# A change to a kernel

A Trainium2 kernel in raw Bass. Each change is traced through the code before it is run; then its result is given, and at the end why.

## The inputs

From the reference program:

~~~python
kernel_name = 'mk_flamingo_gated_d1_seqx_r8_426a03'
~~~

The reference program's inputs, by name, type and shape:

~~~text
x: float32 [8, 128, 128]
ctx_1024: float32 [8, 128, 128]
fside_Bx1xSxS2_0: float32 [8, 1, 128, 128]
g_xattn: float32 [1]
g_ffn: float32 [1]
L0_xattn_Wq: float32 [1024, 128]
L0_xattn_Wk: float32 [1024, 128]
L0_xattn_Wv: float32 [1024, 128]
L0_xattn_Wo: float32 [128, 1024]
L0_ffn_shared_gate: float32 [256, 128]
L0_ffn_shared_up: float32 [256, 128]
L0_ffn_shared_down: float32 [128, 256]
L0_ffn_gate_w: float32 [8, 128, 256]
L0_ffn_up_w: float32 [8, 128, 256]
L0_ffn_down_w: float32 [8, 256, 128]
L0_ffn_router_w: float32 [8, 128]
L0_ffn_routing_bias: float32 [8]
~~~

## The kernel

This version passes the check below. Parts that the changes do not touch are left out, as marked.

~~~python
from contextlib import ExitStack
from itertools import islice
import concourse.bass as bass
from concourse import mybir
ALU = mybir.AluOpType
ACT = mybir.ActivationFunctionType
F32 = mybir.dt.float32
F32R = mybir.dt.float32r
I32 = mybir.dt.int32
AX = mybir.AxisListType.X
P = 128
B = 8
HEADS = 16
DK = 64
INNER = HEADS * DK
CHUNKS = INNER // P
PAIRS = B // 2
GROUPS = 2 * B
E_ROUTED = 8
EXPERTS = E_ROUTED + 1
I_FFN = 256
EPS = 1e-5
HUGE = 3.0e38
PROJ_USES = 6
XT_USES = 2
LN2_STEPS = 10
SEED = float(0x5EF759DF - (1 << 30))
NEWTON = 3
WARM_UP = 3
def build(nc, x, ctxT, mask, wqT, wkT, wvT, woT, gu, down, routerT, rows, ident, out):
    with ExitStack() as stack:
        def sb(name, shape, dt=F32):
            return stack.enter_context(nc.sbuf_tensor(name, shape, dt))
        def bank(name):
            return stack.enter_context(nc.psum_tensor(name, [P, 512], F32))
        def sem(name):
            return stack.enter_context(nc.semaphore(name))
# ... lines 38 to 40 left out
        tanh_g = sb("tanh_g", [P, 2])
# ... lines 42 to 45 left out
        router_sb = sb("router_sb", [P, E_ROUTED])
# ... lines 47 to 49 left out
        x_sb = sb("x_sb", [P, B, P])
# ... lines 51 to 71 left out
        xn2T = sb("xn2T", [P, B * P])
        xn2T_hi, xn2T_lo = sb("xn2T_hi", [P, B * P], F32R), sb("xn2T_lo", [P, B * P], F32R)
# ... lines 74 to 76 left out
        down_sb = [sb(f"down{i}", [P, 2, P]) for i in range(2)]
        silu_sb = sb("silu_sb", [P, 2, 512])
        h_sb = sb("h_sb", [P, 2, 2, 512])
# ... lines 80 to 82 left out
        w_all = sb("w_all", [P, EXPERTS, B])
        w_col = [sb(f"w_col{i}", [P, B]) for i in range(2)]
        s_bank = [bank("s_even"), bank("s_odd")]
        pt_bank = [bank("pt0"), bank("pt1")]
        proj_bank = {"q": bank("proj_q"), "k": bank("proj_k")}
        o_bank = bank("o_bank")
        misc = bank("misc")
        g_bank, u_bank = [s_bank[0], pt_bank[0]], [s_bank[1], pt_bank[1]]
        d_bank = [proj_bank["q"], proj_bank["k"]]
        in_x0, in_x, in_ctx0, in_ctx = sem("in_x0"), sem("in_x"), sem("in_ctx0"), sem("in_ctx")
        in_w = {n: [sem(f"in_w{n}0"), sem(f"in_w{n}1")] for n in "qkv"}
        in_wo, in_ident, in_rows, in_router = sem("in_wo"), sem("in_ident"), sem("in_rows"), sem("in_router")
        in_mask = [sem("in_mask0"), sem("in_mask1")]
        in_gu = [sem("in_gu0"), sem("in_gu1")]
        in_down = [sem("in_down0"), sem("in_down1")]
        out_sem = sem("out_sem")
        tanh_ready = sem("tanh_ready")
        whi_ready = {n: sem(f"w{n}hi_ready") for n in "qkv"}
        wlo_ready = {n: [sem(f"w{n}lo_ready{i}") for i in range(2)] for n in "qkv"}
# ... lines 102 to 105 left out
        xn2_ready = sem("xn2_ready")
        xthi_ready = sem("xthi_ready")
        cvhi_ready, cvlo_ready = sem("cvhi_ready"), sem("cvlo_ready")
        misc_done, misc_free = sem("misc_done"), sem("misc_free")
        warm_ready = sem("warm_ready")
        q_done, q_free = sem("q_done"), sem("q_free")
        k_done, k_free = sem("k_done"), sem("k_free")
        s_done, ttr_done = sem("s_done"), sem("ttr_done")
        exp_done, rinv_ready, norm_done = sem("exp_done"), sem("rinv_ready"), sem("norm_done")
        t_done = sem("t_done")
        pt0_free, pt1_free = sem("pt0_free"), sem("pt1_free")
        o_done, ot_ready = sem("o_done"), sem("ot_ready")
        xn2t_ready, xn2hi_ready = sem("xn2t_ready"), sem("xn2hi_ready")
        carrier_ready = sem("carrier_ready")
        guhi_ready, gulo_ready = sem("guhi_ready"), sem("gulo_ready")
        gu_done, silu_done, h_done = sem("gu_done"), sem("silu_done"), sem("h_done")
        d_done, acc_done = sem("d_done"), sem("acc_done")
        wcol_ready = sem("wcol_ready")
        r_done, z_ready, ez_ready = sem("r_done"), sem("z_ready"), sem("ez_ready")
        route_step, shared_ready = sem("route_step"), sem("shared_ready")
        block = stack.enter_context(nc.Block())
        @block.sync
        def _(sp):
            def load_w(name, src, half):
                cols = slice(half * 512, (half + 1) * 512)
                sp.dma_start(w_raw[name][:, cols], src[:, cols]).then_inc(in_w[name][half], 16)
            load_w("k", wkT, 0)
            sp.dma_start(ctx_sb[:, 0:2 * P], ctxT[:, 0:2 * P]).then_inc(in_ctx0, 16)
            sp.dma_start(x_sb[:, 0:2, :], x[:, 0:2, :]).then_inc(in_x0, 16)
            load_w("k", wkT, 1)
            load_w("q", wqT, 0)
            load_w("q", wqT, 1)
            sp.dma_start(x_sb[:, 2:B, :], x[:, 2:B, :]).then_inc(in_x, 16)
            sp.dma_start(mask_sb[0][:], mask[0]).then_inc(in_mask[0], 16)
            load_w("v", wvT, 0)
            load_w("v", wvT, 1)
            sp.dma_start(ctx_sb[:, 2 * P:], ctxT[:, 2 * P:]).then_inc(in_ctx, 16)
            sp.dma_start(mask_sb[1][:], mask[1]).then_inc(in_mask[1], 16)
            sp.dma_start(wo_sb[:], woT).then_inc(in_wo, 16)
            sp.dma_start(router_sb[:], routerT).then_inc(in_router, 16)
            for e in range(2):
                sp.dma_start(gu_raw[e][:], gu[e]).then_inc(in_gu[e], 16)
                sp.dma_start(down_sb[e][:], down[e]).then_inc(in_down[e], 16)
            with sp.Fori(1, PAIRS) as p:
                for i in range(2):
                    sp.wait_ge(ttr_done, HEADS * (2 * p + i - 1))
                    sp.dma_start(mask_sb[i][:], mask[bass.ds(2 * p + i, 1)].rearrange("o q k -> (o q) k")).then_inc(in_mask[i], 16)
            def load_expert(e, i):
                sp.wait_ge(gulo_ready, e - 1)
                sp.dma_start(gu_raw[i][:], gu[bass.ds(e, 1)].rearrange("o h i -> (o h) i")).then_inc(in_gu[i], 16)
                sp.wait_ge(d_done, 2 * (e - 1))
                sp.dma_start(down_sb[i][:], down[bass.ds(e, 1)].rearrange("o i c h -> (o i) c h")).then_inc(in_down[i], 16)
            with sp.Fori(1, EXPERTS // 2) as q:
                load_expert(2 * q, 0)
                load_expert(2 * q + 1, 1)
            load_expert(EXPERTS - 1, 0)
            for half in range(2):
                sp.wait_ge(acc_done, 2 * (EXPERTS - 1) + half + 1)
                tiles = slice(half * B // 2, (half + 1) * B // 2)
                sp.dma_start(out[:, tiles, :], x_sb[:, tiles, :]).then_inc(out_sem, 16)
            sp.wait_ge(out_sem, 32)
        @block.tensor
        def _(pe):
            def three_pass(dst, a_hi, a_lo, b_hi, b_lo):
                pe.matmul(dst, a_hi, b_hi, start=True, stop=False)
                pe.matmul(dst, a_lo, b_hi, start=False, stop=False)
                return pe.matmul(dst, a_hi, b_lo, start=False, stop=True)
            def xn_transposes(batches, bank):
                for i, b in enumerate(batches):
                    mm = pe.transpose(bank[:, i * P:(i + 1) * P], xn[:, b, :], ident_sb[:])
                mm.then_inc(misc_done, 1)
            def project_unit(name, cols, u, at, done):
                hi, lo = (xT_hi, xT_lo) if name == "q" else (ck_hi, ck_lo)
                for c in (2 * u, 2 * u + 1):
                    w = slice(c * P, (c + 1) * P)
                    mm = three_pass(at[:, (c % 2) * 2 * P:(c % 2 + 1) * 2 * P], w_hi[name][:, w], w_lo[name][:, w],
                                    hi[:, cols], lo[:, cols])
                mm.then_inc(done, 1)
            def project(pair, u, name):
                free, done = (q_free, q_done) if name == "q" else (k_free, k_done)
                pe.wait_ge(free, PROJ_USES * pair + u)
                project_unit(name, bass.ds(pair * 2 * P, 2 * P), u, proj_bank[name], done)
            def project_v(pair, i):
                tok = slice(i * P, (i + 1) * P)
                pe.wait_ge(cvlo_ready, pair + 1)
                for half, (name, free, done) in enumerate((("q", q_free, q_done), ("k", k_free, k_done))):
                    pe.wait_ge(free, PROJ_USES * pair + 4 + i)
                    cols = slice(half * 512, (half + 1) * 512)
                    three_pass(proj_bank[name][:], cv_hi[:, tok], cv_lo[:, tok], w_hi["v"][:, cols],
                               w_lo["v"][:, cols]).then_inc(done, 1)
            def scores(g, pair, r, units=None):
                i, half = r // 2, r % 2
                q_units, k_units = units or (2 * half + 2, 2 * half + 2)
                pe.wait_ge(q_free, PROJ_USES * pair + q_units)
                pe.wait_ge(k_free, PROJ_USES * pair + k_units)
                if not (isinstance(g, int) and g == 0):
                    pe.wait_ge(ttr_done, 8 * g)
                for j in range(4):
                    for odd in range(2):
                        rows = slice(DK * odd, DK * (odd + 1))
                        mm = pe.matmul(s_bank[odd][:, j * P:(j + 1) * P], qT[rows, 4 * half + j, i * P:(i + 1) * P],
                                       kT[rows, 4 * half + j, i * P:(i + 1) * P], start=True, stop=True)
                mm.then_inc(s_done, 1)
            def transposes(g, r):
                for u, free in enumerate((pt0_free, pt1_free)):
                    pe.wait_ge(norm_done, 2 * g + u + 1)
                    if not (isinstance(g, int) and g == 0):
                        pe.wait_ge(free, g)
                    for j in range(4):
                        mm = pe.transpose(pt_bank[u][:, j * P:(j + 1) * P], probs[:, r, 4 * u + j, :], ident_sb[:])
                    mm.then_inc(t_done, 1)
            def values(g, pair, r):
                i, half = r // 2, r % 2
                pe.wait_ge(q_free, PROJ_USES * pair + 5 + i)
                pe.wait_ge(k_free, PROJ_USES * pair + 5 + i)
                pe.wait_ge(pt0_free, g + 1)
                pe.wait_ge(pt1_free, g + 1)
                if not (isinstance(g, int) and g == 0):
                    pe.wait_ge(ot_ready, g)
                for j in range(4):
                    for odd in range(2):
                        h = 8 * half + 2 * j + odd
                        mm = pe.matmul(o_bank[DK * odd:DK * (odd + 1), j * P:(j + 1) * P],
                                       v_sb[i][:, h * DK:(h + 1) * DK], probsT[:, half, 2 * j + odd, :],
                                       start=True, stop=True)
                mm.then_inc(o_done, 1)
            def out_project(b, use):
                pe.wait_ge(ot_ready, 2 * b + 2)
                pe.wait_ge(misc_free, use)
                for c in range(CHUNKS):
                    mm = pe.matmul(misc[:, 0:P], oT[:, c // 4, c % 4, :], wo_sb[:, c, :],
                                   start=(c == 0), stop=(c == CHUNKS - 1))
                mm.then_inc(misc_done, 1)
            def xn2_transposes(batches, use):
                pe.wait_ge(xn2_ready, batches[-1] + 1)
                pe.wait_ge(misc_free, use)
                xn_transposes(batches, misc)
            pe.wait_ge(warm_ready, 1)
            for _ in range(WARM_UP):
                pe.matmul(misc[:], warm[:, 0:P], warm[:], start=True, stop=True)
            first = slice(0, 2 * P)
            pe.wait_ge(cklo_ready, 1)
            pe.wait_ge(wlo_ready["k"][0], 1)
            project_unit("k", first, 0, proj_bank["k"], k_done)
            project_unit("k", first, 1, proj_bank["q"], q_done)
            pe.wait_ge(in_ident, 16)
            pe.wait_ge(xn_ready, 2)
            xn_transposes(range(2), misc)
            pe.wait_ge(wlo_ready["k"][1], 1)
            pe.wait_ge(k_free, 1)
            project_unit("k", first, 2, proj_bank["k"], k_done)
            pe.wait_ge(wlo_ready["q"][0], 1)
            pe.wait_ge(misc_free, 1)
            pe.wait_ge(q_free, 1)
            project_unit("q", first, 0, proj_bank["q"], q_done)
            pe.wait_ge(k_free, 2)
            project_unit("q", first, 1, proj_bank["k"], k_done)
            pe.wait_ge(q_free, 2)
            project_unit("k", first, 3, proj_bank["q"], q_done)
            pe.wait_ge(wlo_ready["q"][1], 1)
            pe.wait_ge(k_free, 3)
            project_unit("q", first, 2, proj_bank["k"], k_done)
            scores(0, 0, 0, units=(2, 3))
# ... lines 269 to 307 left out
                out_project(2 * p + 1, use + 1)
                scores(g + 6, p + 1, 2)
                project_v(p + 1, 1)
                values(g + 4, p + 1, 0)
            def gate_up(n, i, half, c):
                tok = slice(half * 512, (half + 1) * 512)
                for dst, at in ((g_bank[c], c * P), (u_bank[c], I_FFN + c * P)):
                    mm = three_pass(dst[:], gu_hi[i][:, at:at + P], gu_lo[i][:, at:at + P], xn2T_hi[:, tok], xn2T_lo[:, tok])
                mm.then_inc(gu_done, 1)
            def down_step(j, i, half):
                pe.wait_ge(h_done, 2 * j + 2)
                for t in range(4):
                    for c in range(2):
                        mm = pe.matmul(d_bank[half][:, t * P:(t + 1) * P], h_sb[:, half, c, t * P:(t + 1) * P],
                                       down_sb[i][:, c, :], start=(c == 0), stop=(c == 1))
                mm.then_inc(d_done, 1)
            last = PAIRS - 1
            use = XT_USES + B - 1
            transposes(13, 1)
            scores(15, last, 3)
            values(13, last, 1)
            xn2_transposes(range(4), use)
            transposes(14, 2)
            out_project(B - 2, use + 1)
            values(14, last, 2)
            transposes(15, 3)
            xn2_transposes(range(4, B - 1), use + 2)
            values(15, last, 3)
            pe.wait_ge(gulo_ready, 1)
            pe.wait_ge(ttr_done, 8 * GROUPS)
            gate_up(0, 0, 0, 0)
            out_project(B - 1, use + 3)
            gate_up(1, 0, 0, 1)
            pe.wait_ge(in_down[0], 16)
            down_step(0, 0, 0)
            xn2_transposes(range(B - 1, B), use + 4)
            pe.wait_ge(h_done, 1)
            pe.wait_ge(misc_free, use + 5)
            pe.wait_ge(in_router, 16)
            for t in range(B):
                mm = pe.matmul(misc[:, t * E_ROUTED:(t + 1) * E_ROUTED], xn2T[:, t * P:(t + 1) * P], router_sb[:],
                               start=True, stop=True)
            mm.then_inc(r_done, 1)
            gate_up(2, 0, 1, 0)
            pe.wait_ge(h_done, 2)
            gate_up(3, 0, 1, 1)
            with pe.Fori(0, E_ROUTED // 2) as q:
                for s in range(4):
                    j = 4 * q + 2 + s
                    i = (s // 2 + 1) % 2
                    if s % 2 == 0:
                        pe.wait_ge(gulo_ready, 2 * q + 2 + s // 2)
                    for c in range(2):
                        pe.wait_ge(h_done, 2 * j + c - 1)
                        gate_up(2 * j + c, i, s % 2, c)
                    if s % 2 == 1:
                        pe.wait_ge(in_down[i], 16 * (q + 1 if i else q + 2))
                    pe.wait_ge(acc_done, j - 1)
                    down_step(j - 1, i if s % 2 else 1 - i, 1 - s % 2)
            pe.wait_ge(acc_done, 2 * EXPERTS - 2)
            down_step(2 * EXPERTS - 1, 0, 1)
        @block.scalar
        def _(act):
            act.wait_ge(warm_ready, 1)
            act.activation(act_scratch[:], warm[:, 0:1], ACT.Exp)
            def split_hi(name, half):
                act.wait_ge(in_w[name][half], 16)
                cols = slice(half * 512, (half + 1) * 512)
                act.copy(w_hi[name][:, cols], w_raw[name][:, cols]).then_inc(whi_ready[name], 1)
            def xT_hi_part(n, batches, bank):
                act.wait_ge(misc_done, n)
                act.copy(xT_hi[:, batches[0] * P:(batches[-1] + 1) * P], bank[:, 0:len(batches) * P]).then_inc(xthi_ready, 1)
            def copy_q(pair, u):
                act.wait_ge(q_done, PROJ_USES * pair + u + 1)
                act.copy(qT[:, 2 * u:2 * u + 2, :].rearrange("p c t -> p (c t)"), proj_bank["q"][:]).then_inc(q_free, 1)
            def copy_v(pair, i):
                act.wait_ge(q_done, PROJ_USES * pair + 5 + i)
                act.copy(v_sb[i][:, 0:512], proj_bank["q"][:]).then_inc(q_free, 1)
            def exps(g, r, u):
                for l in range(4 * u, 4 * u + 4):
                    act.wait_ge(ttr_done, 8 * g + l + 1)
                    e = act.activation(probs[:, r, l, :], probs[:, r, l, :], ACT.Exp, bias=negmax[:, r, l:l + 1],
                                       scale=-1.0, accum_out=rowsum[:, r, l:l + 1])
                e.then_inc(exp_done, 1)
            def copy_pt(g, r):
                act.wait_ge(t_done, 2 * g + 1)
                act.copy(probsT[:, r % 2, 0:4, :].rearrange("p h q -> p (h q)"), pt_bank[0][:]).then_inc(pt0_free, 1)
            def copy_xn2T(batches, use):
                act.wait_ge(misc_done, use + 1)
                cols, n = slice(batches[0] * P, (batches[-1] + 1) * P), len(batches) * P
                act.copy(xn2T_hi[:, cols], misc[:, 0:n]).then_inc(xn2hi_ready, 1)
                act.copy(xn2T[:, cols], misc[:, 0:n]).then_inc(xn2t_ready, 1)
            split_hi("k", 0)
            act.wait_ge(in_ctx0, 16)
            act.copy(ck_hi[:, 0:2 * P], ctx_sb[:, 0:2 * P]).then_inc(ckhi_ready, 1)
            split_hi("k", 1)
            split_hi("q", 0)
            split_hi("q", 1)
            def copy_first(dst, u, n):
                act.wait_ge(q_done, n)
                act.copy(dst[:, 2 * u:2 * u + 2, :].rearrange("p c t -> p (c t)"), proj_bank["q"][:]).then_inc(q_free, 1)
            copy_first(kT, 1, 1)
            xT_hi_part(1, range(2), misc)
# ... lines 411 to 413 left out
            copy_first(kT, 3, 3)
            act.wait_ge(in_rows, 16)
            act.activation(tanh_g[:], gates, ACT.Tanh).then_inc(tanh_ready, 1)
            copy_first(qT, 3, 4)
            exps(0, 0, 0)
# ... lines 419 to 445 left out
                copy_pt(g + 4, 0)
                exps(g + 6, 2, 0)
                copy_v(p + 1, 1)
                exps(g + 6, 2, 1)
            def silu(n, c):
                act.wait_ge(gu_done, n + 1)
                act.activation(silu_sb[:, c, :], g_bank[c][:], ACT.Silu).then_inc(silu_done, 1)
            use = XT_USES + B - 1
            copy_pt(13, 1)
            exps(15, 3, 0)
            exps(15, 3, 1)
            copy_xn2T(range(4), use)
            copy_pt(14, 2)
            copy_pt(15, 3)
            copy_xn2T(range(4, B - 1), use + 2)
            silu(0, 0)
            silu(1, 1)
            copy_xn2T(range(B - 1, B), use + 4)
            silu(2, 0)
            silu(3, 1)
            act.wait_ge(z_ready, 1)
            act.activation(ez[:], z[:], ACT.Exp, scale=-1.0).then_inc(ez_ready, 1)
            with act.Fori(0, E_ROUTED // 2) as q:
                for s in range(4):
                    for c in range(2):
                        silu(8 * q + 4 + 2 * s + c, c)
        @block.vector
        def _(dve):
            def carry_wait(column):
                dve.memset(carrier[:, column:column + 1], 0.0)
            def norm1_steps(tiles, n):
                a, b = tiles[0], tiles[-1] + 1
                var, sq, y = half_var[:, a:b], square[:, a:b], rstd[:, a:b]
                for t in tiles:
                    dve.bn_stats(stats[:, t, :], x_sb[:, t, :]).then_inc(ln1_step, 1)
                    yield
                n += b - a
# ... lines 483 to 487 left out
                dve.wait_ge(ln1_step, n)
                dve.tensor_scalar(var, moments[:, a:b, 1], EPS, -0.5, ALU.add, ALU.mult).then_inc(ln1_step, 1)
                yield
                dve.wait_ge(ln1_step, n + 1)
                dve.tensor_scalar(y.bitcast(I32), var.bitcast(I32), -0.5, SEED, ALU.mult, ALU.add).then_inc(ln1_step, 1)
                yield
                n += 2
# ... lines 495 to 510 left out
            def split_lo(name, half):
                dve.wait_ge(whi_ready[name], half + 1)
                cols = slice(half * 512, (half + 1) * 512)
                dve.tensor_tensor(w_lo[name][:, cols], w_raw[name][:, cols], w_hi[name][:, cols].bitcast(F32),
                                  ALU.subtract).then_inc(wlo_ready[name][half], 1)
            def xT_lo_part(n, batches, bank):
                dve.wait_ge(xthi_ready, n)
                cols = slice(batches[0] * P, (batches[-1] + 1) * P)
                dve.tensor_tensor(xT_lo[:, cols], bank[:, 0:len(batches) * P], xT_hi[:, cols].bitcast(F32),
                                  ALU.subtract).then_inc(misc_free, 1)
            def copy_k(pair, u):
                dve.wait_ge(k_done, PROJ_USES * pair + u + 1)
                dve.tensor_copy(kT[:, 2 * u:2 * u + 2, :].rearrange("p c t -> p (c t)"), proj_bank["k"][:]).then_inc(k_free, 1)
            def copy_v(pair, i):
                dve.wait_ge(k_done, PROJ_USES * pair + 5 + i)
                dve.tensor_copy(v_sb[i][:, 512:], proj_bank["k"][:]).then_inc(k_free, 1)
            def mask_max(g, b2, r, between=iter(())):
                dve.wait_ge(s_done, g + 1)
                dve.wait_ge(in_mask[r // 2], 16 * (b2 + 1))
                carry_wait(0)
                for l in range(8):
                    dve.tensor_tensor_reduce(probs[:, r, l, :], s_bank[l % 2][:, (l // 2) * P:(l // 2 + 1) * P],
                                             mask_sb[r // 2][:], -1.0, HUGE, ALU.add, ALU.min,
                                             negmax[:, r, l:l + 1]).then_inc(ttr_done, 1)
                    next(between, None)
            def recips(g, r, quads=(0, 1)):
                for u in quads:
                    dve.wait_ge(exp_done, 2 * g + u + 1)
                    dve.reciprocal(rinv[:, r, 4 * u:4 * u + 4], rowsum[:, r, 4 * u:4 * u + 4]).then_inc(rinv_ready, 1)
            def copy_pt(g, r):
                dve.wait_ge(t_done, 2 * g + 2)
                dve.tensor_copy(probsT[:, r % 2, 4:8, :].rearrange("p h q -> p (h q)"), pt_bank[1][:]).then_inc(pt1_free, 1)
            def copy_o(g, r):
                dve.wait_ge(o_done, g + 1)
                dve.tensor_copy(oT[:, r % 2, :, :].rearrange("p c q -> p (c q)"), o_bank[:]).then_inc(ot_ready, 1)
            def x_of(b):
                return x_sb[:, bass.ds(b, 1), :].rearrange("p o d -> p (o d)")
            def add_attention(b, use):
                dve.wait_ge(misc_done, use + 1)
                dve.scalar_tensor_tensor(x_of(b), misc[:, 0:P], tanh_g[:, 0:1], x_of(b), ALU.mult, ALU.add).then_inc(misc_free, 1)
            def norm2_steps(b, use):
                n = LN2_STEPS * b
                dve.wait_ge(misc_free, use + 1)
                carry_wait(1)
                dve.bn_stats(stats2[:], x_of(b)).then_inc(ln2_step, 1)
                yield
                dve.wait_ge(ln2_step, n + 1)
                carry_wait(1)
                dve.bn_aggr(moments2[:], stats2[:]).then_inc(ln2_step, 1)
                yield
                dve.wait_ge(ln2_step, n + 2)
                dve.tensor_scalar(half_var2[:], moments2[:, 1:2], EPS, -0.5, ALU.add, ALU.mult).then_inc(ln2_step, 1)
                yield
                dve.wait_ge(ln2_step, n + 3)
                dve.tensor_scalar(rstd2[:].bitcast(I32), half_var2[:].bitcast(I32), -0.5, SEED, ALU.mult,
                                  ALU.add).then_inc(ln2_step, 1)
                yield
                for k in range(NEWTON):
                    dve.wait_ge(ln2_step, n + 4 + 2 * k)
                    dve.tensor_scalar(square2[:], rstd2[:], rstd2[:], half_var2[:], ALU.mult, ALU.mult).then_inc(ln2_step, 1)
                    yield
                    dve.wait_ge(ln2_step, n + 5 + 2 * k)
                    dve.scalar_tensor_tensor(rstd2[:], square2[:], 1.5, rstd2[:], ALU.add, ALU.mult).then_inc(ln2_step, 1)
                    yield
                dve.wait_ge(ln2_step, n + LN2_STEPS)
                xn_b = xn[:, bass.ds(b, 1), :].rearrange("p o d -> p (o d)")
                dve.tensor_scalar(xn_b, x_of(b), moments2[:, 0:1], rstd2[:], ALU.subtract, ALU.mult).then_inc(xn2_ready, 1)
                yield
            def run(steps, count):
                for _ in range(count):
                    next(steps, None)
            def finish(steps):
                for _ in steps:
                    pass
            def xn2T_lo_part(n, batches):
                dve.wait_ge(xn2hi_ready, n)
                dve.wait_ge(xn2t_ready, n)
                cols = slice(batches[0] * P, (batches[-1] + 1) * P)
                dve.tensor_tensor(xn2T_lo[:, cols], misc[:, 0:len(batches) * P], xn2T_hi[:, cols].bitcast(F32),
                                  ALU.subtract).then_inc(misc_free, 1)
            def copy_first(dst, u, n):
                dve.wait_ge(k_done, n)
                dve.tensor_copy(dst[:, 2 * u:2 * u + 2, :].rearrange("p c t -> p (c t)"), proj_bank["k"][:]).then_inc(k_free, 1)
            dve.memset(warm[:], 0.0).then_inc(warm_ready, 1)
            split_lo("k", 0)
            dve.wait_ge(ckhi_ready, 1)
            dve.tensor_tensor(ck_lo[:, 0:2 * P], ctx_sb[:, 0:2 * P], ck_hi[:, 0:2 * P].bitcast(F32),
                              ALU.subtract).then_inc(cklo_ready, 1)
# ... lines 599 to 627 left out
            with dve.Fori(0, PAIRS - 1) as p:
# ... lines 629 to 661 left out
                finish(steps)
            def hidden(n, half, c):
                dve.wait_ge(silu_done, n + 1)
                dve.tensor_tensor(h_sb[:, half, c, :], silu_sb[:, c, :], u_bank[c][:], ALU.mult).then_inc(h_done, 1)
            def column(e, i):
                dve.tensor_copy(w_col[i][:], w_all[:, bass.ds(e, 1), :].rearrange("p o t -> p (o t)")).then_inc(wcol_ready, 1)
            def add_expert(j, e, i, half):
                dve.wait_ge(d_done, j + 1)
                dve.wait_ge(wcol_ready, e + 1)
                if not (isinstance(j, int) and j < 2):
                    dve.wait_ge(acc_done, j - 1)
                for t in range(4):
                    tile = 4 * half + t
                    a = dve.scalar_tensor_tensor(x_sb[:, tile, :], d_bank[half][:, t * P:(t + 1) * P],
                                                 w_col[i][:, tile:tile + 1], x_sb[:, tile, :], ALU.mult, ALU.add)
                a.then_inc(acc_done, 1)
            use = XT_USES + B - 1
            copy_pt(13, 1)
            mask_max(15, PAIRS - 1, 3)
            copy_o(13, 1)
            recips(15, 3)
            xn2T_lo_part(1, range(4))
            copy_pt(14, 2)
            add_attention(B - 2, use + 1)
            steps = norm2_steps(B - 2, use + 1)
            run(steps, 2)
            copy_o(14, 2)
            run(steps, 4)
            finish(steps)
            copy_pt(15, 3)
            copy_o(15, 3)
            xn2T_lo_part(2, range(4, B - 1))
            dve.tensor_copy(w_all[:, 0, :], tanh_g[:, 1:2].to_broadcast([P, B])).then_inc(shared_ready, 1)
            dve.wait_ge(shared_ready, 1)
            column(0, 0)
            hidden(0, 0, 0)
            add_attention(B - 1, use + 3)
            steps = norm2_steps(B - 1, use + 3)
            run(steps, 8)
            hidden(1, 0, 1)
            finish(steps)
            xn2T_lo_part(3, range(B - 1, B))
            add_expert(0, 0, 0, 0)
            dve.wait_ge(in_rows, 16)
            dve.wait_ge(r_done, 1)
            dve.tensor_tensor(z[:], misc[:, 0:B * E_ROUTED].rearrange("p (t e) -> p t e", t=B),
                              bias_sb.unsqueeze(1).to_broadcast([P, B, E_ROUTED]), ALU.add).then_inc(z_ready, 1)
            hidden(2, 1, 0)
            hidden(3, 1, 1)
            def tiles(a):
                return a[:].unsqueeze(2).to_broadcast([P, B, E_ROUTED])
            def routing_steps():
                done = [0]
                def chained(instruction):
                    done[0] += 1
                    instruction.then_inc(route_step, 1)
                    return done[0]
                def first_of(values, top, hot):
                    yield chained(dve.tensor_reduce(top[:], values[:], AX, ALU.max))
                    yield chained(dve.tensor_tensor(cand[:], values[:], tiles(top), ALU.is_equal))
                    yield chained(dve.tensor_tensor(cand[:], cand[:], iota_sb.unsqueeze(1).to_broadcast([P, B, E_ROUTED]), ALU.mult))
                    yield chained(dve.tensor_reduce(first[:], cand[:], AX, ALU.min))
                    yield chained(dve.tensor_tensor(hot[:], cand[:], tiles(first), ALU.is_equal))
                yield chained(dve.tensor_scalar(den[:], ez[:], 1.0, None, ALU.add))
                yield chained(dve.reciprocal(prob[:], den[:]))
                yield from first_of(prob, top1, hot1)
                yield chained(dve.scalar_tensor_tensor(prob2[:], hot1[:], -2.0, prob[:], ALU.mult, ALU.add))
                yield from first_of(prob2, top2, hot2)
                yield chained(dve.tensor_tensor(total[:], top1[:], top2[:], ALU.add))
                yield chained(dve.reciprocal(total[:], total[:]))
                yield chained(dve.tensor_scalar(total[:], total[:], tanh_g[:, 1:2], None, ALU.mult))
                yield chained(dve.tensor_tensor(hot1[:], hot1[:], tiles(top1), ALU.mult))
                yield chained(dve.tensor_tensor(hot2[:], hot2[:], tiles(top2), ALU.mult))
                yield chained(dve.tensor_tensor(hot1[:], hot1[:], hot2[:], ALU.add))
                yield chained(dve.tensor_tensor(w_all[:, 1:, :].rearrange("p e t -> p t e"), hot1[:], tiles(total), ALU.mult))
            ROUTING_STEPS = 20
            def run_routing(steps, count):
                for _ in range(count):
                    n = next(steps, None)
                    if n is not None:
                        dve.wait_ge(route_step, n)
            def two_experts(q, routing=iter(())):
                for s in range(4):
                    j = 4 * q + 2 + s
                    for c in range(2):
                        hidden(2 * j + c, s % 2, c)
                        run_routing(routing, ROUTING_STEPS // 3)
                    i = (s // 2 + 1) % 2
                    e = 2 * q + 1 + s // 2
                    if s % 2:
                        run_routing(routing, ROUTING_STEPS)
                        dve.wait_ge(route_step, ROUTING_STEPS)
                        column(e, i)
                        add_expert(j - 1, e, i, 0)
                    else:
                        add_expert(j - 1, e - 1, 1 - i, 1)
            routing = routing_steps()
            dve.wait_ge(ez_ready, 1)
            run_routing(routing, ROUTING_STEPS // 3)
            two_experts(0, routing)
            with dve.Fori(1, E_ROUTED // 2) as q:
                two_experts(q)
            add_expert(2 * EXPERTS - 1, E_ROUTED, 0, 1)
        @block.gpsimd
        def _(pool):
            pool.memset(carrier[:, 2:3], 0.0).then_inc(carrier_ready, 1)
            pool.wait_ge(carrier_ready, 1)
            def carry_wait():
                pool.tensor_tensor(carrier[:, 3:4], carrier[:, 2:3], carrier[:, 2:3], ALU.add)
            def split_ctx(pair):
                cols = bass.ds(pair * 2 * P, 2 * P)
                pool.tensor_copy(cv_hi[:], ctx_sb[:, cols]).then_inc(cvhi_ready, 1)
                pool.wait_ge(cvhi_ready, pair + 1)
                carry_wait()
                pool.tensor_tensor(cv_lo[:], ctx_sb[:, cols], cv_hi[:].bitcast(F32), ALU.subtract).then_inc(cvlo_ready, 1)
            def split_lo(name, half):
                pool.wait_ge(whi_ready[name], half + 1)
                cols = slice(half * 512, (half + 1) * 512)
                pool.tensor_tensor(w_lo[name][:, cols], w_raw[name][:, cols], w_hi[name][:, cols].bitcast(F32),
                                   ALU.subtract).then_inc(wlo_ready[name][half], 1)
            def normalise(g, r):
                for u in range(2):
                    quad = probs[:, r, 4 * u:4 * u + 4, :]
                    pool.wait_ge(rinv_ready, 2 * g + u + 1)
                    pool.tensor_tensor(quad, quad, rinv[:, r, 4 * u:4 * u + 4].unsqueeze(2).to_broadcast([P, 4, P]),
                                       ALU.mult).then_inc(norm_done, 1)
            def split_expert(e, i, n):
                pool.wait_ge(in_gu[i], 16 * n)
                carry_wait()
                pool.tensor_copy(gu_hi[i][:], gu_raw[i][:]).then_inc(guhi_ready, 1)
                pool.wait_ge(guhi_ready, e + 1)
                pool.tensor_tensor(gu_lo[i][:], gu_raw[i][:], gu_hi[i][:].bitcast(F32), ALU.subtract).then_inc(gulo_ready, 1)
            pool.dma_start(ident_sb[:], ident).then_inc(in_ident, 16)
            pool.dma_start(rows_sb[:], rows.partition_broadcast(P)).then_inc(in_rows, 16)
            split_lo("k", 1)
            split_lo("q", 1)
            pool.wait_ge(in_ctx0, 16)
            split_ctx(0)
            split_lo("v", 0)
            split_lo("v", 1)
            pool.wait_ge(in_ctx, 16)
            pool.tensor_copy(ck_hi[:, 2 * P:], ctx_sb[:, 2 * P:]).then_inc(ckhi_rest, 1)
            pool.wait_ge(ckhi_rest, 1)
            pool.tensor_tensor(ck_lo[:, 2 * P:], ctx_sb[:, 2 * P:], ck_hi[:, 2 * P:].bitcast(F32),
                               ALU.subtract).then_inc(cklo_rest, 1)
            for g in range(3):
                normalise(g, g)
            with pool.Fori(0, PAIRS - 1) as p:
                normalise(4 * p + 3, 3)
                pool.wait_ge(k_done, PROJ_USES * (p + 1))
                carry_wait()
                split_ctx(p + 1)
                for r in range(3):
                    normalise(4 * p + 4 + r, r)
            split_expert(0, 0, 1)
            normalise(GROUPS - 1, 3)
            split_expert(1, 1, 1)
            def next_expert(e, i, n):
                pool.wait_ge(gu_done, 4 * (e - 1))
                split_expert(e, i, n)
            with pool.Fori(1, EXPERTS // 2) as q:
                next_expert(2 * q, 0, q + 1)
                next_expert(2 * q + 1, 1, q + 1)
            next_expert(EXPERTS - 1, 0, EXPERTS // 2 + 1)
def kernel(x, ctx_1024, fside_Bx1xSxS2_0, g_xattn, g_ffn, L0_xattn_Wq, L0_xattn_Wk, L0_xattn_Wv, L0_xattn_Wo,
           L0_ffn_shared_gate, L0_ffn_shared_up, L0_ffn_shared_down, L0_ffn_gate_w, L0_ffn_up_w, L0_ffn_down_w,
# ... lines 828 to 852 left out
    args = {n: nc.dram_tensor(n, v.shape, mybir.dt.from_np(v.dtype), kind="ExternalInput").ap() for n, v in arrays.items()}
    args["out"] = nc.dram_tensor("out", (P, B, P), F32, kind="ExternalOutput").ap()
# ... lines 855 to 858 left out
~~~

## The check

Each version is built for the chip and then run in the instruction-level simulator with its race detector on. The run must end, and the outputs must be finite and agree with the reference within bounds. A version can fail by a data race, a semaphore race, a deadlock, NaN or inf, wrong values, a read of memory that it has not written, or a refusal by the build. The simulator fills memory that was never written with NaN and refuses most reads of bytes that still belong to an earlier tile.

## Change 1, to the kernel above

~~~diff
--- before.py
+++ after.py
@@ -18,6 +18,7 @@
 GROUPS = 2 * B
 E_ROUTED = 8
 EXPERTS = E_ROUTED + 1
+STEPS = 2 * EXPERTS
 I_FFN = 256
 EPS = 1e-5
 HUGE = 3.0e38
@@ -120,6 +121,7 @@
         guhi_ready, gulo_ready = sem("guhi_ready"), sem("gulo_ready")
         gu_done, silu_done, h_done = sem("gu_done"), sem("silu_done"), sem("h_done")
         d_done, acc_done = sem("d_done"), sem("acc_done")
+        d_last, acc_last = sem("d_last"), sem("acc_last")
         wcol_ready = sem("wcol_ready")
         r_done, z_ready, ez_ready = sem("r_done"), sem("z_ready"), sem("ez_ready")
         route_step, shared_ready = sem("route_step"), sem("shared_ready")
@@ -159,11 +161,12 @@
                 load_expert(2 * q, 0)
                 load_expert(2 * q + 1, 1)
             load_expert(EXPERTS - 1, 0)
-            for half in range(2):
-                sp.wait_ge(acc_done, 2 * (EXPERTS - 1) + half + 1)
-                tiles = slice(half * B // 2, (half + 1) * B // 2)
+            sp.wait_ge(acc_done, STEPS - 1)
+            sp.dma_start(out[:, 0:B // 2, :], x_sb[:, 0:B // 2, :]).then_inc(out_sem, 16)
+            for n, tiles in ((2, slice(B // 2, B // 2 + 2)), (4, slice(B // 2 + 2, B))):
+                sp.wait_ge(acc_last, n)
                 sp.dma_start(out[:, tiles, :], x_sb[:, tiles, :]).then_inc(out_sem, 16)
-            sp.wait_ge(out_sem, 32)
+            sp.wait_ge(out_sem, 48)
         @block.tensor
         def _(pe):
             def three_pass(dst, a_hi, a_lo, b_hi, b_lo):
@@ -236,10 +239,6 @@
                     mm = pe.matmul(misc[:, 0:P], oT[:, c // 4, c % 4, :], wo_sb[:, c, :],
                                    start=(c == 0), stop=(c == CHUNKS - 1))
                 mm.then_inc(misc_done, 1)
-            def xn2_transposes(batches, use):
-                pe.wait_ge(xn2_ready, batches[-1] + 1)
-                pe.wait_ge(misc_free, use)
-                xn_transposes(batches, misc)
             pe.wait_ge(warm_ready, 1)
             for _ in range(WARM_UP):
                 pe.matmul(misc[:], warm[:, 0:P], warm[:], start=True, stop=True)
@@ -314,44 +313,60 @@
                 for dst, at in ((g_bank[c], c * P), (u_bank[c], I_FFN + c * P)):
                     mm = three_pass(dst[:], gu_hi[i][:, at:at + P], gu_lo[i][:, at:at + P], xn2T_hi[:, tok], xn2T_lo[:, tok])
                 mm.then_inc(gu_done, 1)
-            def down_step(j, i, half):
+            def down_step(j, i, half, last=False):
                 pe.wait_ge(h_done, 2 * j + 2)
                 for t in range(4):
                     for c in range(2):
                         mm = pe.matmul(d_bank[half][:, t * P:(t + 1) * P], h_sb[:, half, c, t * P:(t + 1) * P],
                                        down_sb[i][:, c, :], start=(c == 0), stop=(c == 1))
-                mm.then_inc(d_done, 1)
+                    if last:
+                        mm.then_inc(d_last, 1)
+                if not last:
+                    mm.then_inc(d_done, 1)
             last = PAIRS - 1
             use = XT_USES + B - 1
+            def router(tiles):
+                for t in tiles:
+                    at = 2 * P + t * E_ROUTED
+                    mm = pe.matmul(proj_bank["k"][:, at:at + E_ROUTED], xn2T[:, t * P:(t + 1) * P], router_sb[:],
+                                   start=True, stop=True)
+                return mm
             transposes(13, 1)
+            pe.wait_ge(xn2_ready, 4)
+            pe.wait_ge(misc_free, use)
+            xn_transposes(range(4), misc)
             scores(15, last, 3)
             values(13, last, 1)
-            xn2_transposes(range(4), use)
             transposes(14, 2)
             out_project(B - 2, use + 1)
             values(14, last, 2)
             transposes(15, 3)
-            xn2_transposes(range(4, B - 1), use + 2)
-            values(15, last, 3)
             pe.wait_ge(gulo_ready, 1)
             pe.wait_ge(ttr_done, 8 * GROUPS)
             gate_up(0, 0, 0, 0)
-            out_project(B - 1, use + 3)
+            values(15, last, 3)
+            pe.wait_ge(xn2_ready, 6)
+            pe.wait_ge(k_free, PROJ_USES * PAIRS)
+            xn_transposes(range(4, 6), proj_bank["k"])
+            pe.wait_ge(in_router, 16)
+            router(range(4))
+            out_project(B - 1, use + 2)
             gate_up(1, 0, 0, 1)
+            pe.wait_ge(xn2t_ready, 2)
+            router(range(4, 6))
             pe.wait_ge(in_down[0], 16)
             down_step(0, 0, 0)
-            xn2_transposes(range(B - 1, B), use + 4)
+            pe.wait_ge(xn2_ready, B)
+            pe.wait_ge(misc_free, use + 4)
+            xn_transposes(range(6, B), misc)
             pe.wait_ge(h_done, 1)
             pe.wait_ge(misc_free, use + 5)
-            pe.wait_ge(in_router, 16)
-            for t in range(B):
-                mm = pe.matmul(misc[:, t * E_ROUTED:(t + 1) * E_ROUTED], xn2T[:, t * P:(t + 1) * P], router_sb[:],
-                               start=True, stop=True)
-            mm.then_inc(r_done, 1)
             gate_up(2, 0, 1, 0)
+            pe.wait_ge(xn2t_ready, 3)
+            router(range(6, B)).then_inc(r_done, 1)
             pe.wait_ge(h_done, 2)
             gate_up(3, 0, 1, 1)
-            with pe.Fori(0, E_ROUTED // 2) as q:
+            def two_experts(q):
                 for s in range(4):
                     j = 4 * q + 2 + s
                     i = (s // 2 + 1) % 2
@@ -362,10 +377,14 @@
                         gate_up(2 * j + c, i, s % 2, c)
                     if s % 2 == 1:
                         pe.wait_ge(in_down[i], 16 * (q + 1 if i else q + 2))
-                    pe.wait_ge(acc_done, j - 1)
+                    if not (isinstance(q, int) and j < 3):
+                        pe.wait_ge(acc_done, j - 2)
                     down_step(j - 1, i if s % 2 else 1 - i, 1 - s % 2)
-            pe.wait_ge(acc_done, 2 * EXPERTS - 2)
-            down_step(2 * EXPERTS - 1, 0, 1)
+            two_experts(0)
+            with pe.Fori(1, E_ROUTED // 2) as q:
+                two_experts(q)
+            pe.wait_ge(acc_done, STEPS - 2)
+            down_step(STEPS - 1, 0, 1, last=True)
         @block.scalar
         def _(act):
             act.wait_ge(warm_ready, 1)
@@ -392,11 +411,11 @@
             def copy_pt(g, r):
                 act.wait_ge(t_done, 2 * g + 1)
                 act.copy(probsT[:, r % 2, 0:4, :].rearrange("p h q -> p (h q)"), pt_bank[0][:]).then_inc(pt0_free, 1)
-            def copy_xn2T(batches, use):
-                act.wait_ge(misc_done, use + 1)
-                cols, n = slice(batches[0] * P, (batches[-1] + 1) * P), len(batches) * P
-                act.copy(xn2T_hi[:, cols], misc[:, 0:n]).then_inc(xn2hi_ready, 1)
-                act.copy(xn2T[:, cols], misc[:, 0:n]).then_inc(xn2t_ready, 1)
+            def copy_xn2T(batches, n, bank):
+                act.wait_ge(misc_done, n)
+                cols, width = slice(batches[0] * P, (batches[-1] + 1) * P), len(batches) * P
+                act.copy(xn2T_hi[:, cols], bank[:, 0:width]).then_inc(xn2hi_ready, 1)
+                act.copy(xn2T[:, cols], bank[:, 0:width]).then_inc(xn2t_ready, 1)
             split_hi("k", 0)
             act.wait_ge(in_ctx0, 16)
             act.copy(ck_hi[:, 0:2 * P], ctx_sb[:, 0:2 * P]).then_inc(ckhi_ready, 1)
@@ -452,15 +471,15 @@
                 act.activation(silu_sb[:, c, :], g_bank[c][:], ACT.Silu).then_inc(silu_done, 1)
             use = XT_USES + B - 1
             copy_pt(13, 1)
+            copy_xn2T(range(4), use + 1, misc)
             exps(15, 3, 0)
             exps(15, 3, 1)
-            copy_xn2T(range(4), use)
             copy_pt(14, 2)
             copy_pt(15, 3)
-            copy_xn2T(range(4, B - 1), use + 2)
             silu(0, 0)
+            copy_xn2T(range(4, 6), use + 3, proj_bank["k"])
             silu(1, 1)
-            copy_xn2T(range(B - 1, B), use + 4)
+            copy_xn2T(range(6, B), use + 5, misc)
             silu(2, 0)
             silu(3, 1)
             act.wait_ge(z_ready, 1)
@@ -582,11 +601,11 @@
             def finish(steps):
                 for _ in steps:
                     pass
-            def xn2T_lo_part(n, batches):
+            def xn2T_lo_part(n, batches, bank):
                 dve.wait_ge(xn2hi_ready, n)
                 dve.wait_ge(xn2t_ready, n)
                 cols = slice(batches[0] * P, (batches[-1] + 1) * P)
-                dve.tensor_tensor(xn2T_lo[:, cols], misc[:, 0:len(batches) * P], xn2T_hi[:, cols].bitcast(F32),
+                dve.tensor_tensor(xn2T_lo[:, cols], bank[:, 0:len(batches) * P], xn2T_hi[:, cols].bitcast(F32),
                                   ALU.subtract).then_inc(misc_free, 1)
             def copy_first(dst, u, n):
                 dve.wait_ge(k_done, n)
@@ -678,33 +697,33 @@
             use = XT_USES + B - 1
             copy_pt(13, 1)
             mask_max(15, PAIRS - 1, 3)
+            xn2T_lo_part(1, range(4), misc)
             copy_o(13, 1)
             recips(15, 3)
-            xn2T_lo_part(1, range(4))
             copy_pt(14, 2)
             add_attention(B - 2, use + 1)
             steps = norm2_steps(B - 2, use + 1)
             run(steps, 2)
             copy_o(14, 2)
-            run(steps, 4)
+            run(steps, 3)
+            copy_pt(15, 3)
             finish(steps)
-            copy_pt(15, 3)
+            dve.tensor_copy(w_all[:, 0, :], tanh_g[:, 1:2].to_broadcast([P, B])).then_inc(shared_ready, 1)
             copy_o(15, 3)
-            xn2T_lo_part(2, range(4, B - 1))
-            dve.tensor_copy(w_all[:, 0, :], tanh_g[:, 1:2].to_broadcast([P, B])).then_inc(shared_ready, 1)
+            hidden(0, 0, 0)
             dve.wait_ge(shared_ready, 1)
             column(0, 0)
-            hidden(0, 0, 0)
+            xn2T_lo_part(2, range(4, 6), proj_bank["k"])
             add_attention(B - 1, use + 3)
             steps = norm2_steps(B - 1, use + 3)
             run(steps, 8)
             hidden(1, 0, 1)
             finish(steps)
-            xn2T_lo_part(3, range(B - 1, B))
             add_expert(0, 0, 0, 0)
+            xn2T_lo_part(3, range(6, B), misc)
             dve.wait_ge(in_rows, 16)
             dve.wait_ge(r_done, 1)
-            dve.tensor_tensor(z[:], misc[:, 0:B * E_ROUTED].rearrange("p (t e) -> p t e", t=B),
+            dve.tensor_tensor(z[:], proj_bank["k"][:, 2 * P:2 * P + B * E_ROUTED].rearrange("p (t e) -> p t e", t=B),
                               bias_sb.unsqueeze(1).to_broadcast([P, B, E_ROUTED]), ALU.add).then_inc(z_ready, 1)
             hidden(2, 1, 0)
             hidden(3, 1, 1)
@@ -740,28 +759,47 @@
                     n = next(steps, None)
                     if n is not None:
                         dve.wait_ge(route_step, n)
-            def two_experts(q, routing=iter(())):
+            def two_experts(q):
                 for s in range(4):
                     j = 4 * q + 2 + s
+                    i = (s // 2 + 1) % 2
                     for c in range(2):
                         hidden(2 * j + c, s % 2, c)
-                        run_routing(routing, ROUTING_STEPS // 3)
-                    i = (s // 2 + 1) % 2
                     e = 2 * q + 1 + s // 2
                     if s % 2:
-                        run_routing(routing, ROUTING_STEPS)
-                        dve.wait_ge(route_step, ROUTING_STEPS)
                         column(e, i)
                         add_expert(j - 1, e, i, 0)
                     else:
                         add_expert(j - 1, e - 1, 1 - i, 1)
             routing = routing_steps()
             dve.wait_ge(ez_ready, 1)
-            run_routing(routing, ROUTING_STEPS // 3)
-            two_experts(0, routing)
+            run_routing(routing, 5)
+            hidden(4, 0, 0)
+            run_routing(routing, 2)
+            hidden(5, 0, 1)
+            run_routing(routing, 5)
+            hidden(6, 1, 0)
+            run_routing(routing, 2)
+            hidden(7, 1, 1)
+            run_routing(routing, ROUTING_STEPS)
+            add_expert(1, 0, 0, 1)
+            column(1, 1)
+            add_expert(2, 1, 1, 0)
+            hidden(8, 0, 0)
+            hidden(9, 0, 1)
+            add_expert(3, 1, 1, 1)
+            hidden(10, 1, 0)
+            hidden(11, 1, 1)
+            column(2, 0)
+            add_expert(4, 2, 0, 0)
             with dve.Fori(1, E_ROUTED // 2) as q:
                 two_experts(q)
-            add_expert(2 * EXPERTS - 1, E_ROUTED, 0, 1)
+            dve.wait_ge(acc_done, STEPS - 2)
+            for t in range(B // 2):
+                tile = B // 2 + t
+                dve.wait_ge(d_last, t + 1)
+                dve.scalar_tensor_tensor(x_sb[:, tile, :], d_bank[1][:, t * P:(t + 1) * P], w_col[0][:, tile:tile + 1],
+                                         x_sb[:, tile, :], ALU.mult, ALU.add).then_inc(acc_last, 1)
         @block.gpsimd
         def _(pool):
             pool.memset(carrier[:, 2:3], 0.0).then_inc(carrier_ready, 1)
@@ -804,8 +842,10 @@
             pool.wait_ge(ckhi_rest, 1)
             pool.tensor_tensor(ck_lo[:, 2 * P:], ctx_sb[:, 2 * P:], ck_hi[:, 2 * P:].bitcast(F32),
                                ALU.subtract).then_inc(cklo_rest, 1)
+            split_expert(0, 0, 1)
             for g in range(3):
                 normalise(g, g)
+            split_expert(1, 1, 1)
             with pool.Fori(0, PAIRS - 1) as p:
                 normalise(4 * p + 3, 3)
                 pool.wait_ge(k_done, PROJ_USES * (p + 1))
@@ -813,9 +853,7 @@
                 split_ctx(p + 1)
                 for r in range(3):
                     normalise(4 * p + 4 + r, r)
-            split_expert(0, 0, 1)
             normalise(GROUPS - 1, 3)
-            split_expert(1, 1, 1)
             def next_expert(e, i, n):
                 pool.wait_ge(gu_done, 4 * (e - 1))
                 split_expert(e, i, n)
~~~

### Trace

1. Hunks in order.
- `STEPS` = 18; new semaphores `d_last`, `acc_last`.
- SP: three stores, gated by `acc_done` 17 and `acc_last` 2, 4; `out_sem` 48.
- PE: `xn2_transposes` and its waits inlined; batches become 0-3 (`misc`), 4-5 (`proj_bank["k"]`), 6-7 (`misc`).
- PE: `down_step(last=True)` increments `d_last` after each tile `t`.
- PE: router logits move to `proj_bank["k"]` columns 256..319, in three pieces.
- PE: expert loop peeled at q=0; `acc_done` wait goes from j-1 to j-2, skipped for j=2.
- ACT: `copy_xn2T` takes a count and a bank; reordered.
- DVE: `xn2T_lo_part` takes a bank; `z` reads `proj_bank["k"]`; q=0 written out; last add done per tile on `d_last`.
- Pool: `split_expert(0)`, `split_expert(1)` move earlier.

2. Counters. `use` = 2+8-1 = 9. In the passing code the first tail use waits `misc_free` >= 9 and ACT waits `misc_done` >= 10, so both stand at 9 before the tail (the loop bodies are left out). New PE `misc_done`: transposes 0-3 give 10, `out_project(6)` 11, transposes 4-5 give 12, `out_project(7)` 13, transposes 6-7 give 14. ACT waits 10, 12, 14; `add_attention` waits 11, 13. DVE `misc_free`: lo part 1 gives 10, attention 6 gives 11, lo part 2 gives 12, attention 7 gives 13, lo part 3 gives 14. `out_project(B - 1, use + 2)` waits 11, which frees `misc`; the 6-7 transposes wait 13; `gate_up(2)` waits 14. The counts agree.

3. Is the early transpose blocked? PE waits `xn2_ready` 4 and `misc_free` 9 before `scores(15)`. The increments come from the DVE loop, lines left out; not decidable. The tail's first `misc_free` increment is number 10, so 9 comes before the DVE tail.

4. `gate_up(0)` moved ahead of `values(15)`. It writes `s_bank[0]` and `s_bank[1]`... by `g_bank = [s_bank[0], pt_bank[0]]`, `u_bank = [s_bank[1], pt_bank[1]]`, c=0 uses both score banks. `pe.wait_ge(ttr_done, 128)` covers the last score reads. Its operands `xn2T_hi/lo[:, 0:512]` are covered by `out_project(6)` having waited `misc_free` >= 10. `gate_up(1)` writes the pt banks after `values(15)` waited `pt0_free`, `pt1_free` >= 16. No gap there.

5. First routing writes into `proj_bank["k"]`. PE order: `xn_transposes(range(4, 6), proj_bank["k"])` with `misc_done` -> 12, then `pe.wait_ge(in_router, 16)`, then `router(range(4))`, four matmuls into columns 256..287 of the same bank, all 128 partitions. On ACT, `copy_xn2T(range(4, 6), 12, proj_bank["k"])` waits only `misc_done` >= 12 and reads columns 0..255. Does anything order the router matmuls against that copy? `router(range(4))` waits on nothing from ACT, and its last matmul carries no increment. ACT's preceding instruction is `silu(0, 0)`, which waits `gu_done` >= 1, raised by `gate_up(0)`, earlier on PE than both. `silu(1)` waits `gu_done` 2 but comes after the copy. So the PE write and the ACT read of one bank and quadrant are unordered. The Trainium skill, PSUM — Partial Sum Buffer, states that two engines in one bank and quadrant collide even at disjoint columns. This is a bank conflict.

6. `router(range(4, 6))` waits `xn2t_ready` >= 2, which closes the ACT reads. DVE's `xn2T_lo_part(2, range(4, 6), proj_bank["k"])` waits the same count 2 and reads columns 0..255. PE has waited `misc_free` only to 11; that read raises it to 12. Before this point PE has no `h_done` wait in the tail. The two matmuls into columns 288..303 and the DVE read are released by the same increment, with no edge between them. A second conflict on the same bank.

7. `down_step(0, 0, 0)` writes `d_bank[0]` = `proj_bank["q"]` after `h_done` >= 2; `values(15)` waited `q_free` >= 6*3+6 = 24. Closed. `router(range(6, 8))` follows `misc_free` >= 14 and `xn2t_ready` >= 3, so its input and the bank are free; `r_done` then gates `z`.

8. Loosened `acc_done`. Step j-1 writes `d_bank[1 - s % 2]`, last read by add j-3, which raises `acc_done` to j-2. j=2: step 1 overwrites `proj_bank["k"]`, logits included, with no `acc_done` wait, but `down_step` waits `h_done` >= 4. `hidden(2)`, `hidden(3)` follow the `z` add on DVE; this is queue order on DVE, and `hidden(4)`, later still, follows `ez_ready`. The `z` read has a completion edge only through `z_ready`, which PE does not wait on; a weaker suspicion, later than step 5. j=3: wait 1, step 2 into bank 0 after add 0. j=10: wait 8, add 7 done, step 9 into bank 1. j=17: wait 15, step 16 into bank 0 after add 14. Final: wait 16, add 15 done, step 17. These agree.

9. DVE peeled block against PE. PE's j=2 needs `h_done` 3, 4; j=3 needs 5, 6, then `acc_done` 1; j=4 needs `h_done` 7, 8 from `hidden(6)`, `hidden(7)`, then `acc_done` 2 from `add_expert(1)`, then `h_done` 8 for step 3. `add_expert(2)` needs `d_done` 3, issued at j=3. `hidden(4)` rewrites `h_sb[:, 0]` after step 0 (add 0 waited `d_done` 1). `hidden(6)` rewrites half 1, read by step 1; it waits `silu_done` 7, behind `gate_up(6)`, issued after step 1 on PE, and matmuls complete in order. `hidden(8)` follows add 2. Routing steps 5+2+5+2 = 14, the rest 6, each waited by `run_routing`, the 20th before `column(1, 1)`. No cycle is visible.

10. Last step. `down_step(17, 0, 1, last=True)` increments `d_last` after tile 0 and goes on writing columns 128..511 of `d_bank[1]` with no wait. DVE does `dve.wait_ge(d_last, 1)` and reads columns 0..127 of the same bank. Tiles 1-3 of the PE are unordered with that read: another bank conflict, present on every schedule. `w_col[0]` holds expert 8, and `add_expert(16)` waited `wcol_ready` 9 before. `d_done` ends at 17, SP needs 14 at most.

11. SP. `acc_done` reaches 17 with add 16 (half 0, tiles 0-3); `acc_last` 2 and 4 cover tiles 4-5 and 6-7; three DMAs give 48. Consistent.

12. Pool. `split_expert(0, 0, 1)` waits `in_gu[0]`, issued by SP before any compute wait, so no cycle. `guhi_ready` counts stay in order 1, 2. The allocations of `gu_raw`, `gu_hi` are left out.

13. Weighing. The counts and loops close, with no deadlock and no illegal operand found. Three unordered pairs on `proj_bank["k"]` remain: `router(range(4))` against the ACT copy, `router(range(4, 6))` against the DVE subtraction, and the tile-wise last step against the DVE reads. All are at disjoint columns, so they count as bank conflicts only. The first met is step 5. The forecast is a data race on that PSUM bank.

Verdict before the run: it fails with a data race (chance of passing: 14 in 100).

### Result

The version failed with a data race.

~~~text
PsumBankConflict: PSUM bank conflict (core 0): Activation READ(proj_k) and the earlier PE WRITE(proj_k) both use PSUM bank 5, partitions 0-31, and nothing orders them: the earlier instruction is PE instruction #707 and engine Activation is only synchronized with PE instructions through #703.
Prior Instruction I-768 :  PE Matmult out=[dt.float32@proj_k_set+280:[[512, 128], [1, 8]]] in=[dt.float32@router_sb_set:[[8, 128], [1, 8]], dt.float32@xn2T_set+384:[[1024, 128], [1, 128]]] start_tensor_calc=True stop_tensor_calc=True tile_size=(128, 128) tile_position=(0, 0) 
Current Instruction I-1413 : ACT TensorCopy wait:S[misc_done]>=12 out=[dt.float32r@xn2T_hi_set+512:[[1024, 128], [1, 256]]] in=[dt.float32@proj_k_set:[[512, 128], [1, 256]]]  update:S[xn2hi_ready]++1
~~~

## Trying a fix

Step 5: the PE write #707 at `proj_k_set+280` is tile 3 of `router(range(4))`; Activation I-1413, waiting `misc_done` 12, is synchronized only through #703, before these four matmuls. Increment 12 must follow them. Steps 6 and 10 need `misc_free` 12 and one bank per final tile.

~~~diff
--- before.py
+++ after.py
@@ -91,4 +91,5 @@
         g_bank, u_bank = [s_bank[0], pt_bank[0]], [s_bank[1], pt_bank[1]]
         d_bank = [proj_bank["q"], proj_bank["k"]]
+        tail_bank = [proj_bank["k"], misc, o_bank, s_bank[0]]
         in_x0, in_x, in_ctx0, in_ctx = sem("in_x0"), sem("in_x"), sem("in_ctx0"), sem("in_ctx")
         in_w = {n: [sem(f"in_w{n}0"), sem(f"in_w{n}1")] for n in "qkv"}
@@ -318,5 +319,6 @@
                 for t in range(4):
                     for c in range(2):
-                        mm = pe.matmul(d_bank[half][:, t * P:(t + 1) * P], h_sb[:, half, c, t * P:(t + 1) * P],
+                        dst = tail_bank[t] if last else d_bank[half]
+                        mm = pe.matmul(dst[:, t * P:(t + 1) * P], h_sb[:, half, c, t * P:(t + 1) * P],
                                        down_sb[i][:, c, :], start=(c == 0), stop=(c == 1))
                     if last:
@@ -346,12 +348,12 @@
             gate_up(0, 0, 0, 0)
             values(15, last, 3)
-            pe.wait_ge(xn2_ready, 6)
             pe.wait_ge(k_free, PROJ_USES * PAIRS)
-            xn_transposes(range(4, 6), proj_bank["k"])
             pe.wait_ge(in_router, 16)
             router(range(4))
+            pe.wait_ge(xn2_ready, 6)
+            xn_transposes(range(4, 6), proj_bank["k"])
             out_project(B - 1, use + 2)
             gate_up(1, 0, 0, 1)
-            pe.wait_ge(xn2t_ready, 2)
+            pe.wait_ge(misc_free, use + 3)
             router(range(4, 6))
             pe.wait_ge(in_down[0], 16)
@@ -799,5 +801,5 @@
                 tile = B // 2 + t
                 dve.wait_ge(d_last, t + 1)
-                dve.scalar_tensor_tensor(x_sb[:, tile, :], d_bank[1][:, t * P:(t + 1) * P], w_col[0][:, tile:tile + 1],
+                dve.scalar_tensor_tensor(x_sb[:, tile, :], tail_bank[t][:, t * P:(t + 1) * P], w_col[0][:, tile:tile + 1],
                                          x_sb[:, tile, :], ALU.mult, ALU.add).then_inc(acc_last, 1)
         @block.gpsimd
~~~

`misc_done` 12 now follows the first router matmuls in PE order, and `misc_free` 12 covers both ACT's copies and DVE's subtraction. Before the last step, `misc_free` 14, `ot_ready` 16 and `h_done` 36 have released the added banks, and with one bank per final tile each tile's read meets no later PE write. The new wait closes no cycle. The main risk is a fault in left-out lines, such as storage shared by the earlier expert splits; a pass is likely. Chance of passing: 84 in 100.

The patched version passed the check.

The run confirms that the patched order passes; it was not run on a chip. The patch cures the fault, but the router and last-step hunks were tested only together. It also adds order: the transposes of 4-5 now follow the `in_router` wait, and `router(range(4, 6))` waits for DVE's subtraction. "Increment 12 must follow them" and "one bank per final tile" are too strong: a PE wait before the router, or one increment after all four tiles, would also give an order.

## Why change 1 failed

Disjoint columns do not help: the rule is per bank and quadrant. The message applies it, and the Trainium skill, PSUM — Partial Sum Buffer, agrees: two engines there collide even at disjoint columns, with error 1004 and wrong reads. A chip is harmed whenever the two overlap (not run). In the original kernel the router wrote `misc` behind `pe.wait_ge(misc_free, use + 5)`, and the last step raised `d_done` only after all four tiles.

The trace in hindsight. The forecast was right. Step 5 decided it. Step 13's count of three pairs is one short: `router(range(4))` is also unordered against the DVE read in `xn2T_lo_part(2, range(4, 6), proj_bank["k"])`, which waits only on counts raised by ACT, and ACT is ordered only after the transposes. The patched version removes that pair too. Steps 2 and 3 rested on left-out loop lines; the run reached the 12 wait, so step 3's early transpose was not blocked. Step 12 left the `gu_raw` and `gu_hi` allocations unseen, and the patched version passed with the expert splits still early. The conflicts of steps 6 and 10 were never reported, as the run stopped at its first failure; the patched version removes both. Step 8's doubt about the `z` read is answered by DVE's order: `down_step(1, ...)` waits for `h_done` >= 4, raised by `hidden(3, 1, 1)` after the `z` add. The patched version keeps these lines, and the simulator accepted them.

To carry over. When a change packs a second matmul output into spare columns of a PSUM bank, or signals a consumer after part of a bank is written, list the matmuls issued into that bank, in a quadrant that the reader reads, after the increment the reader waits on. Each needs an ordering against that reader, disjoint columns or not.
